# Coupled FitzHugh-Nagumo oscillators stepped in time, then two attention layers

A Trainium2 kernel in raw Bass, and a series of changes to it. Each change is traced through the code, then its result is given.

Each engine has its own block, and counting semaphores order accesses both across engines and within one engine. In the time loop GpSimd forms `drive`, ScalarE supplies tanh and squares, TensorE multiplies by the coupling matrix split into two fp16 parts, and VectorE runs four stages per step through `addend` and `reduced`. The tiles `Z[0]` to `Z[2]` hold q in their first `CB` columns and p in the second; stage 3 takes p from `Z[3]` and its q from `q4h`. The two attention layers then run per batch, with the front of the next batch woven into the back of the current one. VectorE's queue is strict FIFO, as the Trainium skill's page "PSUM — Partial Sum Buffer" states, and the kernel lets a wait on one instruction's increment cover the instructions ahead of it: the wait on `s_w[k]` stands for `cub` as well as `wv_`.

## The inputs

The reference program's inputs, by name, type and shape:

~~~text
x: float32 [8, 256, 512]
cond_2048: float32 [8, 512]
L0_cond_b: float32 [512]
L1_cond_coupling: float32 [512, 512]
L1_cond_bias: float32 [512]
L2_cond_Wq: float32 [16, 256, 16]
L2_cond_Wk: float32 [16, 256, 16]
L2_cond_Wv: float32 [16, 256, 16]
L2_cond_Wo: float32 [256, 256]
L3_cond_W_emb: float32 [512, 1024]
L3_cond_b_emb: float32 [1024]
L3_cond_g_norm: float32 [512]
L3_cond_W_qkv: float32 [512, 1536]
L3_cond_g_q: float32 [32]
L3_cond_g_k: float32 [32]
L3_cond_W_out: float32 [512, 512]
~~~

## The kernel

This version passes the check below. Parts that the changes do not touch are left out, as marked.

~~~python
from contextlib import ExitStack
import concourse.bass as bass
from concourse import mybir
F32 = mybir.dt.float32
F16 = mybir.dt.float16
I32 = mybir.dt.int32
ALU = mybir.AluOpType
ACT = mybir.ActivationFunctionType
AX = mybir.AxisListType
RMAX = bass.bass_isa.ReduceOp.max
P = 128
DT = 0.01
H = DT / 2
EPSILON, ALPHA, BETA, CLAMP = 0.08, 0.7, 0.8, 20.0
SHIFT = ALPHA / BETA
RMS_EPS = 1e-6
BIG = 3.0e38
class Signal:
    def __init__(self, sem, per, base=0):
        self.sem, self.per, self.base, self.n = sem, per, base, 0
    def by(self, ins):
        self.n += 1
        ins.then_inc(self.sem, 1)
        return self.n
    def wait(self, eng, turn, n):
        eng.wait_ge(self.sem, turn * self.per + (self.base + n))
def build(nc, x, cond, L0_b, coupling, L1_bias, Wq, Wk, Wv, Wo, W_emb, b_emb, g_norm, W_qkv, g_q, g_k,
          W_out, out):
    B, T, D = x.shape
    TAPS = cond.shape[0]
    C = D // P
    TC = T // P
    CB = C * B
    HEADS, DK = Wq.shape[0], Wq.shape[2]
    DH = g_q.shape[0]
    NH = D // DH
    HPC = P // DH
    SCALE2 = float(DK) ** -0.5
    SCALE3 = float(DH) ** -0.5
    assert (B, C, TC, TAPS, DK, DH) == (8, 4, 2, 8, 16, 32)
    with ExitStack() as ctx:
        def sb(name, shape, dt=F32):
            return ctx.enter_context(nc.sbuf_tensor(name, shape, dt))
        def sem(name):
            return ctx.enter_context(nc.semaphore(name))
        padded = sb("padded_x", [P, (T + TAPS - 1) * CB])
        drive = sb("drive", [P, T, CB])
        trace = sb("trace", [P, (T + 1) * CB])
        c_hi = sb("c_hi", [P, C, D], F16)
# ... lines 50 to 75 left out
        Z = [sb(f"stage{k}_qp", [P, 2 * CB]) for k in range(4)]
        tanh_hl = sb("tanh_hl", [P, C, 2 * B], F16)
        tanh_f = sb("tanh_f", [P, CB])
        qsq = sb("qsq", [P, CB])
        yv = sb("q_minus_beta_p", [P, CB])
        wv_ = sb("linear_part", [P, CB])
        cub = sb("cubic_part", [P, CB])
# ... lines 83 to 141 left out
        bank = [ctx.enter_context(nc.psum_tensor(f"bank{i}", [P, 512], F32)) for i in range(5)]
        psC = ctx.enter_context(nc.psum_tensor("psC", [P, 6, 256], F32))
        bank += [psC[:, 2 * i:2 * i + 2, :].rearrange("p a b -> p (a b)") for i in range(3)]
        HALF = CB // 2
        CH = C // 2
# ... lines 147 to 177 left out
        s_clip = sem("qp_clipped")
        s_p = [None] + [sem(f"stage{k}_p") for k in range(1, 4)]
        s_y = [sem(f"stage{k}_y") for k in range(3)]
        s_acc = [None, sem("stage1_acc"), sem("stage2_acc")]
        s_accd = sem("acc_plus_drive")
# ... lines 183 to 192 left out
        def r8(a):
            return a.rearrange("p (c b) -> p c b", b=B)
        def signal(name, per):
            return Signal(sem(name), per, 1)
# ... lines 197 to 217 left out
        S = tail_signals()
        MAX_ROW, KEY_SCORES, WEIGHTED, HEAD_TURNED, L2_OUT = 0, (2, 4), 6, 8, 10
        @block.sync
        def _(sp):
# ... lines 222 to 229 left out
            for r, v in ((13, g_q), (14, g_k)):
                sp.dma_start(rows[r:r + 1, :].rearrange("o (h d) -> o h d", d=DH),
                             one(v).unsqueeze(1).to_broadcast([1, NH, DH])).then_inc(s_lr, 16)
            with sp.Fori(0, B // 2) as i:
                for j in range(4):
                    sp.wait_ge(s_xt, i * 4 + 1)
                    sp.dma_start(xl[j], x[bass.ds(i * 2 + j // 2, 1), (j % 2) * P:(j % 2 + 1) * P, :]
                                 .rearrange("o t d -> (o t) d")).then_inc(s_xl[j], 16)
            sp.dma_start(wemb, W_emb.rearrange("(c p) n -> p c n", p=P)).then_inc(s_ld, 16)
# ... lines 239 to 245 left out
            def masks(f):
                S["st"].wait(sp, f, 0)
                row = cond[bass.ds(f, 1), :]
                sp.dma_start(hmask[:], row.to_broadcast([DK, D])).then_inc(S["hm"].sem, 16)
                sp.dma_start(k2t[32:33, :], row).then_inc(S["hm"].sem, 16)
            def store(b):
                for tc in range(TC):
                    S["res"].wait(sp, b, tc + 1)
                    sp.dma_start(out[bass.ds(b, 1), tc * P:(tc + 1) * P, :].rearrange("o t d -> (o t) d"),
                                 res[:, tc]).then_inc(S["stored"].sem, 16)
            masks(0)
            with sp.Fori(0, B - 1) as b:
                masks(b + 1)
                store(b)
# ... lines 260 to 262 left out
        def _(pool):
# ... lines 264 to 286 left out
            ch = Signal(s_pool, 6, 3)
            with pool.Fori(0, T) as t:
                ch.wait(pool, t, 0)
                win = padded[:, bass.ds(t * CB, TAPS * CB)]
                g.tensor_tensor(prod[:], win, taps[:].rearrange("p k c -> p (k c)"), ALU.mult).then_inc(s_pool, 1)
                g.tensor_tensor(xb[:], padded[:, bass.ds(t * CB + (TAPS - 1) * CB, CB)], conv_bias[:],
                                ALU.add).then_inc(s_pool, 1)
                ch.wait(pool, t, 2)
# ... lines 295 to 301 left out
                ch.wait(pool, t, 6)
                g.tensor_tensor(drive[:, bass.ds(t, 1), :].rearrange("p o c -> p (o c)"), dsum[:], h_sigma[:],
                                ALU.mult).then_inc(s_drv, 1)
            pool.wait_ge(s_prm, 1)
# ... lines 306 to 308 left out
            def batch_params(f):
                S["xnt"].wait(pool, f, 0)
                S["h2"].wait(pool, f, 0)
                S["par"].by(g.tensor_copy(par[:], params[:, bass.ds(f, 1), :].rearrange("p o c -> p (o c)")))
            def x3_rms(f):
                S["ms"].wait(pool, f, 1)
                S["r3"].by(g.tensor_tensor(r3[:], ms3[:], halves[:, 0:TC], ALU.pow))
            def back(b):
                S["x3"].wait(pool, b, 2)
                S["rs"].wait(pool, b, 0)
                S["keep"].by(g.tensor_tensor(x3k, x3, ones[:].unsqueeze(2).to_broadcast([P, TC, D]), ALU.mult))
                for i in range(4):
                    S["hm3"].wait(pool, b, i + 1)
                    S["hr"].by(g.tensor_tensor(hr[:, i], hms[:, i], halves[:], ALU.pow))
            batch_params(0)
            x3_rms(0)
            with pool.Fori(0, B - 1) as b:
                back(b)
                batch_params(b + 1)
# ... lines 328 to 330 left out
        def _(act):
            a = nc.scalar
            with act.Fori(0, B // 2) as i:
                for j in (1, 3):
                    act.wait_ge(s_xt, i * 4 + (j + 2))
                    bb, tc = i * 2 + j // 2, j % 2
                    dst = padded[:, (TAPS - 1 + tc * P) * CB:(TAPS - 1 + (tc + 1) * P) * CB] \
                        .rearrange("p (t c b) -> p b c t", c=C, b=B)
                    a.copy(dst[:, bass.ds(bb, 1)].rearrange("p o c t -> p (o c) t"),
                           bank[j][:].rearrange("p (c t) -> p c t", c=C)).then_inc(s_xe[1], 1)
            a.preload_act_table(ACT.Tanh)
            act.wait_ge(s_const, 1)
            scale = []
            for j in range(3):
                reg = act.alloc_register(f"tanh_scale{j}")
                act.reg_load(reg, cs[0:1, j:j + 1].bitcast(I32))
                scale.append(reg)
            with act.Fori(0, T) as t:
                step = act.snap(t + 1)
                for k in range(4):
                    src, s = ((q3, scale[2]), (Z[1][:, 0:CB], scale[0]), (Z[2][:, 0:CB], scale[0]),
# ... lines 352 to 358 left out
                    if k == 0:
                        act.wait_ge(s_clip, step)
                        a.activation(qsq[:], Z[0][:, 0:CB], ACT.Square, scale=scale[0]).then_inc(s_sq[0], 1)
                        a.activation(trace[:, bass.ds(t * CB, CB)], Z[0][:, 0:CB], ACT.Copy)
                    else:
                        a.activation(qsq[:], src, ACT.Square, scale=s).then_inc(s_sq[k], 1)
            act.wait_ge(s_clip, T + 1)
# ... lines 366 to 368 left out
            def x2_first(f):
                S["xtr"].wait(act, f, 1)
                S["x3"].wait(act, f, 0)
                S["x2"].by(a.copy(x2[:, 0], bank[6][:]))
            def queries_values(f):
                S["proj"].wait(act, f, 1)
                S["st"].wait(act, f, 0)
                S["qkv2"].by(a.activation(q2t[0:DK, :], bank[6][0:DK, :], ACT.Copy, scale=SCALE2))
                S["proj"].wait(act, f, 2)
                S["pv"].wait(act, f, 0)
                S["qkv2"].by(a.copy(v2[:, :, 0:DK], bank[7][:, 0:C * DK].rearrange("p (c k) -> p c k", c=C)))
            def max_row(f):
                S["mt"].wait(act, f, 1)
                S["mrow"].by(a.copy(q2t[64:65, :], bank[6][0:1, :]))
            def key_exps(f, n):
                for kc in (2 * n, 2 * n + 1):
                    S["st"].wait(act, f, kc + 1)
                    S["e2"].by(a.activation(e2[:, kc], bank[6 + kc % 2][:], ACT.Exp))
            def head_turned(f):
                S["h2t"].wait(act, f, 1)
                S["h2e"].by(a.copy(head2t[:], bank[7][0:DK, :]))
            def x3_squares(f):
                S["xnp"].wait(act, f, 0)
                for tc in range(TC):
                    S["x3"].wait(act, f, tc + 1)
                    S["ss"].by(a.activation(x3n[:, tc], x3[:, tc], ACT.Square, accum_out=ss3[:, tc:tc + 1]))
            def normed_turned(f, b):
                S["par"].wait(act, f, 1)
                if b is not None:
                    S["qkv"].wait(act, b, 6)
                for dc in range(C):
                    if dc % 2 == 0:
                        S["xnp"].wait(act, f, dc // 2 + 1)
                    S["xnt"].by(a.activation(xnt[:, dc], bank[6 + dc // 2][:, (dc % 2) * T:(dc % 2 + 1) * T],
                                             ACT.Identity, bias=par[:, 8 + dc:9 + dc], scale=par[:, 4 + dc:5 + dc]))
            def back(b, f):
                def squares(i):
                    S["qkv"].wait(act, b, i // 2 * 3 + i % 2 + 1)
                    if i >= 2:
                        S["hs"].wait(act, b, i - 1)
                    S["sqr"].by(a.activation(sqs[i % 2][:], bank[i // 2 * 3 + i % 2][:], ACT.Square))
                def values(tc):
                    S["qkv"].wait(act, b, tc * 3 + 3)
                    S["pv3"].wait(act, b, 0)
                    S["v3"].by(a.activation(v3h[:, tc], bank[tc * 3 + 2][:], ACT.Copy, scale=vscale[:, 0:1]))
# ... lines 414 to 430 left out
                def exps(h):
                    S["m3"].wait(act, b, h + 1)
                    if h >= 2:
                        S["et"].wait(act, b, h - 1)
                    for tc in range(TC):
                        e = a.activation(e3[h % 2][:, tc], bank[h % 2][:, tc * T:(tc + 1) * T], ACT.Exp,
                                         bias=negmax3[:, h % 2, tc:tc + 1],
                                         accum_out=den3[:, tc, h:h + 1])
                    S["e3"].by(e)
# ... lines 440 to 470 left out
            normed_turned(0, None)
            with act.Fori(0, B - 1) as b:
                back(b, b + 1)
            back(B - 1, None)
        @block.tensor
        def _(pe):
# ... lines 477 to 482 left out
            ins.then_inc(s_colp, 1)
            with pe.Fori(0, B // 2) as i:
                for j in range(4):
                    pe.wait_ge(s_xl[j], i * 16 + 16)
# ... lines 487 to 507 left out
            pe.wait_ge(s_chi, 2)
            with pe.Fori(0, T) as t:
                step = pe.snap(t + 1)
                for k in range(4):
                    def lows(x, y):
                        for kc in range(CH * x, CH * (x + 1)):
                            for m in range(CH):
                                mm(ps_prod[y][:, y, m * B:(m + 1) * B],
                                   c_lo[:, kc, (CH * y + m) * P:(CH * y + m + 1) * P], tanh_hl[:, kc, 0:B],
                                   start=(kc == 0 and m == 0), stop=False, skip_group_check=True)
                    def highs(x, y):
                        for m in range(CH):
                            for kc in range(CH * x, CH * (x + 1)):
                                both = tanh_hl[:, kc, :].rearrange("p (s b) -> p s b", s=2)
                                ins = mm(ps_prod[y][:, :, m * B:(m + 1) * B],
                                         c_hi[:, kc, (CH * y + m) * P:(CH * y + m + 1) * P], both,
                                         start=False, stop=(kc == C - 1 and m == CH - 1), skip_group_check=True)
                        return ins
# ... lines 526 to 539 left out
            def x2_turns(f):
                S["xnt"].wait(pe, f, 0)
                S["x2t"].wait(pe, f, 5)
                for tc in range(TC):
                    for c in range(C):
                        ins = tr(bank[6 + tc][:, c * P:(c + 1) * P], x2t[:, c, tc * P:(tc + 1) * P], ident[:])
                    S["xtr"].by(ins)
            def projections(f):
                S["x2"].wait(pe, f, 2)
                for tc in range(TC):
                    ins = mm(bank[6][:], wqk2[:, tc], x2[:, tc], start=(tc == 0), stop=(tc == TC - 1))
                S["proj"].by(ins)
                for c in range(C):
                    for tc in range(TC):
                        ins = mm(bank[7][:, c * DK:(c + 1) * DK], x2[:, tc, c * P:(c + 1) * P], wv2[:, tc],
                                 start=(tc == 0), stop=(tc == TC - 1))
                S["proj"].by(ins)
# ... lines 557 to 566 left out
            def max_row(f):
                S["mx"].wait(pe, f, 4)
                for qc in range(C):
                    ins = tr(bank[6][0:1, qc * P:(qc + 1) * P], negmax2[:, qc:qc + 1], ident[:])
                S["mt"].by(ins)
            def key_scores(f, n):
                if n == 0:
                    S["mrow"].wait(pe, f, 1)
                for kc in (2 * n, 2 * n + 1):
                    if kc >= 2:
                        S["e2"].wait(pe, f, kc - 1)
                    S["st"].by(mm(bank[6 + kc % 2][:], k2t[0:65, kc * P:(kc + 1) * P], q2t[0:65, :], start=True,
                                  stop=True))
            def weighted_values(f):
                S["e2"].wait(pe, f, 4)
                for qc in range(C):
                    for kc in range(C):
                        ins = mm(bank[6][:, qc * 17:(qc + 1) * 17], e2[:, kc, qc * P:(qc + 1) * P], v2[:, kc],
                                 start=(kc == 0), stop=(kc == C - 1))
                S["pv"].by(ins)
            def head_turned(f):
                S["h2"].wait(pe, f, 3)
                for qc in range(C):
                    ins = tr(bank[7][0:DK, qc * P:(qc + 1) * P], head2[:, qc], ident[:])
                S["h2t"].by(ins)
            def l2_out(f):
                S["h2e"].wait(pe, f, 1)
                for tc in range(TC):
                    S["o2"].by(mm(bank[6 + tc][:], wo_sum[:, tc * P:(tc + 1) * P], head2t[:], start=True, stop=True))
            def normed_turns(f):
                for dc in range(C):
                    for tc in range(TC):
                        S["x3n"].wait(pe, f, tc + 1)
                        ins = tr(bank[6 + dc // 2][:, (dc % 2) * T + tc * P:(dc % 2) * T + (tc + 1) * P],
                                 x3n[:, tc, dc * P:(dc + 1) * P], ident[:])
                    if dc % 2:
                        S["xnp"].by(ins)
            def back(b, f):
                def qkv(m):
                    tc, j = m // 3, m % 3
                    for dc in range(C):
                        ins = mm(bank[m][:], xnt[:, dc, tc * P:(tc + 1) * P], wqkv[:, dc, j * D:(j + 1) * D],
                                 start=(dc == 0), stop=(dc == C - 1))
                    S["qkv"].by(ins)
                def qk_turns(i):
                    S["qkn"].wait(pe, b, i + 1)
                    if i == 2:
                        S["v3l"].wait(pe, b, 1)
                    for c in range(C):
                        ins = tr(bank[i // 2 * 3 + i % 2][:, c * P:(c + 1) * P], qkn[i % 2][:, c * P:(c + 1) * P],
                                 ident[:])
                    S["qkp"].by(ins)
# ... lines 619 to 641 left out
                def scores(h):
                    c = h // HPC
                    if h >= 2:
                        S["e3"].wait(pe, b, h - 1)
                    for tc in range(TC):
                        ins = mm(bank[h % 2][:, tc * T:(tc + 1) * T], qth[h % HPC][:, c, tc * P:(tc + 1) * P],
                                 kt[:, c, :], start=True, stop=True)
                    S["s3"].by(ins)
                def turn(h):
                    S["e3"].wait(pe, b, h + 1)
                    if h >= 2:
# ... lines 653 to 659 left out
                def pv(h):
                    S["etl"].wait(pe, b, h + 1)
                    for tc in range(TC):
                        for n, (kc, e, vv) in enumerate((kc, e, vv) for e, vv in
                                                        ((e3t_lo, v3h), (e3t_hi, v3l), (e3t_hi, v3h))
                                                        for kc in range(TC)):
                            ins = mm(bank[4 + tc][:, h * DH:(h + 1) * DH], e[h % 2][:, kc, tc * P:(tc + 1) * P],
                                     vv[:, kc, h * DH:(h + 1) * DH], start=(n == 0), stop=(n == 3 * TC - 1))
                    S["pv3"].by(ins)
# ... lines 669 to 671 left out
                for h in range(NH):
                    if h + 2 < NH:
                        scores(h + 2)
                    if h >= 2:
                        pv(h - 2)
                    turn(h)
                    if f is not None:
                        if h == MAX_ROW:
# ... lines 680 to 699 left out
                S["ote"].wait(pe, b, 2)
                for tc in range(TC):
                    for dc in range(C):
                        ins = mm(bank[2 + tc][:], o_t[:, dc, tc * P:(tc + 1) * P], wout[:, dc], start=(dc == 0),
                                 stop=(dc == C - 1))
                    S["op"].by(ins)
            x2_turns(0)
            projections(0)
            query_scores(0, 0)
            query_scores(0, 1)
            max_row(0)
            key_scores(0, 0)
            key_scores(0, 1)
            weighted_values(0)
            head_turned(0)
            l2_out(0)
            normed_turns(0)
            with pe.Fori(0, B - 1) as b:
                back(b, b + 1)
            back(B - 1, None)
        @block.vector
        def _(dve):
            v = nc.vector
            STT = v.scalar_tensor_tensor
            chain = [0]
            def link(ins):
                chain[0] += 1
                ins.then_inc(s_vec0, 1)
                dve.wait_ge(s_vec0, chain[0])
            dve.wait_ge(s_lc, 16)
            v.tensor_reduce(cmax[:, 0:1], coup.rearrange("p c m -> p (c m)"), AX.X, ALU.max,
                            apply_absolute_value=True).then_inc(s_cm, 1)
            dve.wait_ge(s_colp, 1)
            v.tensor_copy(cols[:].rearrange("p c r -> p (c r)"), bank[4][:, 0:64]).then_inc(s_cols, 1)
            dve.wait_ge(s_cols, 1)
            dve.wait_ge(s_cma, 1)
            link(v.tensor_scalar(pow2[:, 0:1], cmax[:, 1:2], H, 2.0 ** -40, ALU.mult, ALU.max))
            link(v.tensor_scalar(pow2[:, 0:1], pow2[:, 0:1], 2.0 ** 60, None, ALU.min))
            link(v.tensor_scalar(ebits[:, 0:1], pow2[:, 0:1].bitcast(I32), 0x7F800000, None, ALU.bitwise_and))
            link(v.tensor_scalar(ebits[:, 1:2], ebits[:, 0:1], -1.0, float(254 << 23), ALU.mult, ALU.add))
            two_e, two_me = ebits[:, 0:1].bitcast(F32), ebits[:, 1:2].bitcast(F32)
            for n, (src, f) in enumerate(((two_e, 2.0 ** -14), (two_e, 2.0 ** -13), (two_e, 2.0 ** -14 / 3),
                                          (two_me, H * 2.0 ** 14), (two_me, CLAMP * 2.0 ** 14),
                                          (two_me, -CLAMP * 2.0 ** 14), (two_me, (CLAMP - SHIFT) * 2.0 ** 14),
                                          (two_me, (-CLAMP - SHIFT) * 2.0 ** 14), (two_me, -SHIFT * 2.0 ** 14),
                                          (two_e, 2.0 ** -14 / H))):
                v.tensor_scalar(cs[:, n:n + 1], src, f, None, ALU.mult)
            link(v.tensor_scalar(pow2[:, 1:2], two_me, 2.0 ** 14, None, ALU.mult))
            v.tensor_copy(taps[:].rearrange("p k (c b) -> p k c b", b=B),
                          cols[:, :, 0:TAPS].rearrange("p c k -> p k c").unsqueeze(3).to_broadcast([P, TAPS, C, B]))
            link(v.tensor_scalar(neg_bias[:], cols[:, :, 9], -1.0, SHIFT, ALU.mult, ALU.add))
            link(v.tensor_tensor(cmaxb[:], cols[:, :, 8], neg_bias[:], ALU.subtract))
            v.tensor_copy(r8(conv_bias[:]), cmaxb[:].unsqueeze(2).to_broadcast([P, C, B]))
            v.tensor_copy(h_sigma[:], cs[:, 3:4].to_broadcast([P, CB])).then_inc(s_par, 1)
            v.memset(upper[:], BIG)
            v.memset(lower[:], -BIG)
            link(v.tensor_scalar(r8(Z[0][:, 0:CB]), cols[:, :, 0:B], pow2[:, 1:2], None, ALU.mult))
            v.tensor_scalar(q3, Z[0][:, 0:CB], 3.0, None, ALU.mult)
            link(v.tensor_scalar(p3, Z[0][:, 0:CB], cs[:, 8:9], None, ALU.add))
            link(v.tensor_scalar(p3, p3, 3.0, None, ALU.mult))
            link(v.tensor_reduce(of_head[:], ident[:].rearrange("p (r j) -> p r j", j=DH), AX.X, ALU.add))
            link(v.tensor_scalar(gains[:, HPC:HPC + 1], cols[:, 0, 14:15], SCALE3, None, ALU.mult))
            link(v.tensor_scalar(gains[:, 0:HPC], of_head[:], cols[:, 0, 13:14], None, ALU.mult))
            v.tensor_reduce(fold[:], ident[:].rearrange("p (a j) -> p j a", j=DK), AX.X, ALU.add).then_inc(s_fold, 1)
            with dve.Fori(0, B // 2) as i:
                for j in (0, 2):
                    dve.wait_ge(s_xt, i * 4 + (j + 2))
                    bb, tc = i * 2 + j // 2, j % 2
                    dst = padded[:, (TAPS - 1 + tc * P) * CB:(TAPS - 1 + (tc + 1) * P) * CB] \
                        .rearrange("p (t c b) -> p b c t", c=C, b=B)
                    v.tensor_copy(dst[:, bass.ds(bb, 1)].rearrange("p o c t -> p (o c) t"),
                                  bank[j][:].rearrange("p (c t) -> p c t", c=C)).then_inc(s_xe[0], 1)
            for mc in range(C):
                dve.wait_ge(s_ct, mc + 1)
                link(v.tensor_scalar(coup_t[:, mc], bank[mc][:], H, pow2[:, 1:2], ALU.mult, ALU.mult))
                link(v.tensor_copy(c_hi[:, mc], coup_t[:, mc]))
                ins = v.tensor_tensor(c_lo[:, mc], coup_t[:, mc], c_hi[:, mc], ALU.subtract)
            ins.then_inc(s_chi, 1)
            dve.wait_ge(s_emb, 1)
            emb = bank[4][:, 64:64 + 2 * CB].rearrange("p (n b) -> p n b", b=B)
            pr = params[:].rearrange("p b n -> p n b")
            v.tensor_copy(pr[:, 0:4], cols[:, :, 0:B])
            bc = lambda r: cols[:, :, r:r + 1].to_broadcast([P, C, B])
            v.tensor_tensor(pr[:, 8:12], emb[:, 4:8], bc(12), ALU.add)
            link(v.tensor_tensor(pr[:, 4:8], emb[:, 0:4], bc(11), ALU.add))
            link(v.tensor_scalar(pr[:, 4:8], pr[:, 4:8], 1.0, None, ALU.add))
            v.tensor_tensor(pr[:, 4:8], pr[:, 4:8], bc(10), ALU.mult).then_inc(s_prm, 1)
            dve.wait_ge(s_prm, 1)
            dve.wait_ge(s_ld, 16 * 7)
            v.tensor_reduce(vmax[:, 0:1], params[:, :, 4:12], AX.XY, ALU.max,
                            apply_absolute_value=True)
            link(v.tensor_reduce(wvmax[:], wqkv[:, :, 2 * D:3 * D], AX.X, ALU.max, apply_absolute_value=True))
            v.tensor_reduce(vmax[:, 1:2], wvmax[:], AX.X, ALU.max).then_inc(s_vm, 1)
            dve.wait_ge(s_wos, 1)
            link(v.tensor_copy(wo_sum[:], bank[7][0:DK, 0:T]))
            v.tensor_scalar(q3, Z[0][:, 0:CB], 3.0, None, ALU.mult).then_inc(s_chi, 1)
            v.tensor_scalar(cs[:, 9:10], two_e, 2.0 ** -14 / H, None, ALU.mult).then_inc(s_const, 1)
            dve.wait_ge(s_chi, 2)
            dve.wait_ge(s_const, 1)
            for x in range(2):
                v.tensor_copy(yv[:, x:x + 1], q3[:, x:x + 1]).then_inc(s_q[0][x], 1)
            def reduced(k, x, step):
                if x == 0:
                    dve.wait_ge(s_b[k], step)
                dve.wait_ge(s_mm[k][x], step)
                v.tensor_reduce((Z[1], Z[2], q4h, sum3)[k][:, HALF * x:HALF * (x + 1)],
                                ps_half[x].rearrange("p s c -> p c s"), AX.X,
                                ALU.add).then_inc(s_q[(k + 1) % 4][x], 1)
            def clip_above(step):
                dve.wait_ge(s_q[0][0], step)
                dve.wait_ge(s_q[0][1], step)
                STT(unclipped[:], sum3[:], 1.0 / 3.0, upper[:], ALU.mult, ALU.min).then_inc(s_up, 1)
            def clip_below(step):
                dve.wait_ge(s_up, step)
                v.tensor_tensor(Z[0][:], unclipped[:], lower[:], ALU.max).then_inc(s_clip, 1)
            def low_part(k, x, step):
                dve.wait_ge(s_tf[k][x], step)
                c = slice(CH * x, CH * (x + 1))
                v.tensor_tensor(tanh_hl[:, c, B:2 * B], r8(tanh_f[:])[:, c], tanh_hl[:, c, 0:B],
                                ALU.subtract).then_inc(s_lo[k][x], 1)
            def addend(k, step, dr):
                q, p = Z[k][:, 0:CB], Z[k][:, CB:2 * CB]
                if k == 0:
                    clip_above(step)
                    low_part(0, 0, step)
                    clip_below(step)
                    low_part(0, 1, step)
                    dve.wait_ge(s_clip, step)
                    dve.wait_ge(s_drv, step)
                    v.tensor_tensor(q_hd[:], dr, q, ALU.add).then_inc(s_hd[0], 1)
                if k in (1, 2):
                    dve.wait_ge(s_q[k][0], step)
                    dve.wait_ge(s_q[k][1], step)
                    STT(yv[:], p, -BETA, q, ALU.mult, ALU.add).then_inc(s_y[k], 1)
                    low_part(k, 0, step)
                    if k == 1:
                        v.tensor_tensor(acc[:], Z[1][:], Z[0][:], ALU.subtract).then_inc(s_acc[1], 1)
                    else:
                        dve.wait_ge(s_acc[1], step)
                        STT(acc[:], Z[2][:], 2.0, acc[:], ALU.mult, ALU.add).then_inc(s_acc[2], 1)
                    low_part(k, 1, step)
                if k == 3:
                    dve.wait_ge(s_q[3][0], step)
                    dve.wait_ge(s_q[3][1], step)
                    dve.wait_ge(s_accd, step)
                    STT(acc_hd[:], q4h[:], 2.0, acc_d[:], ALU.mult, ALU.add).then_inc(s_hd[3], 1)
                    low_part(3, 0, step)
                    STT(acc[:, CB:2 * CB], p, 1.0 - H * EPSILON * BETA, acc[:, CB:2 * CB], ALU.mult,
                        ALU.add).then_inc(s_accp, 1)
                    low_part(3, 1, step)
                dve.wait_ge(s_sq[k], step)
                STT(cub[:], qsq[:], 3.0, q if k < 3 else q4h[:], ALU.subtract, ALU.mult)
                if k in (0, 3):
                    dve.wait_ge(s_hd[k], step)
                if k == 2:
                    dve.wait_ge(s_hd2, step)
                STT(wv_[:], p, -H, (q_hd, q_hd, q_hd2, acc_hd)[k][:], ALU.mult, ALU.add).then_inc(s_w[k], 1)
                if k == 0:
                    STT(yv[:], p, -BETA, q, ALU.mult, ALU.add).then_inc(s_y[0], 1)
                if k in (1, 2):
                    dve.wait_ge(s_y[k], step)
                    STT(Z[k + 1][:, CB:2 * CB], yv[:], (1, 1, 2)[k] * H * EPSILON, Z[0][:, CB:2 * CB],
                        ALU.mult, ALU.add).then_inc(s_p[k + 1], 1)
                if k == 3:
                    dve.wait_ge(s_accp, step)
                    STT(p3, q4h[:], 2 * H * EPSILON, acc[:, CB:2 * CB], ALU.mult, ALU.add)
                dve.wait_ge(s_w[k], step)
                STT(psC[:, 2:4, 0:HALF], cub[:].rearrange("p (x c) -> p x c", x=2), -(1, 1, 1, 2)[k] * H / 3,
                    wv_[:].rearrange("p (x c) -> p x c", x=2), ALU.mult, ALU.add).then_inc(s_b[k], 1)
                if k == 0:
                    dve.wait_ge(s_y[0], step)
                    STT(Z[1][:, CB:2 * CB], yv[:], H * EPSILON, Z[0][:, CB:2 * CB], ALU.mult,
                        ALU.add).then_inc(s_p[1], 1)
            def stages(step, dr):
                for k in range(3):
                    addend(k, step, dr)
                    reduced(k, 0, step)
                    if k == 0:
                        STT(q_hd2[:], Z[0][:, 0:CB], 0.5, dr, ALU.mult, ALU.add).then_inc(s_hd2, 1)
                    if k == 2:
                        dve.wait_ge(s_acc[2], step)
                        v.tensor_tensor(acc_d[:], dr, acc[:, 0:CB], ALU.add).then_inc(s_accd, 1)
                    reduced(k, 1, step)
                addend(3, step, dr)
            stages(1, drive[:, 0])
            for t_, (q_bound, p_bound) in ((upper, (cs[:, 4:5], cs[:, 6:7])), (lower, (cs[:, 5:6], cs[:, 7:8]))):
                link(v.tensor_copy(t_[:, 0:CB], q_bound.to_broadcast([P, CB])))
                link(v.tensor_copy(t_[:, CB:2 * CB], p_bound.to_broadcast([P, CB])))
            STEPS = 3
            assert (T - 1) % STEPS == 0
            with dve.Fori(0, (T - 1) // STEPS) as turn:
                first = dve.snap(turn * STEPS)
                step = dve.snap(first + 1)
                for i in range(STEPS):
                    reduced(3, 0, step)
                    reduced(3, 1, step)
                    step = dve.snap(first + (i + 2))
                    stages(step, drive[:, bass.ds(first + (i + 1), 1), :].rearrange("p o c -> p (o c)"))
            reduced(3, 0, T)
            reduced(3, 1, T)
            clip_above(T + 1)
            clip_below(T + 1)
            dve.wait_ge(s_vma, 2)
            link(v.tensor_scalar(vscale[:, 1:2], vmax[:, 2:3], (D ** 0.5 + 1) * 1.01 * D, vmax[:, 3:4], ALU.mult,
                                 ALU.mult))
            link(v.tensor_scalar(vscale[:, 1:2], vscale[:, 1:2], 2.0 ** -100, 2.0 ** 100, ALU.max, ALU.min))
            link(v.tensor_scalar(vbits[:, 0:1], vscale[:, 1:2].bitcast(I32), 0x7F800000, None, ALU.bitwise_and))
            link(v.tensor_scalar(vbits[:, 1:2], vbits[:, 0:1], -1.0, float(254 << 23), ALU.mult, ALU.add))
            v.tensor_scalar(vscale[:, 0:1], vbits[:, 1:2].bitcast(F32), 2.0 ** 14, None,
                            ALU.mult).then_inc(s_vs, 1)
            dve.wait_ge(s_vs, 1)
            dve.wait_ge(s_tr, 1)
            tr3 = trace[:, CB:(T + 1) * CB].rearrange("p (t c b) -> p b c t", c=C, b=B)
            dr3 = drive[:].rearrange("p t (c b) -> p b c t", b=B)
            def x2_features(f):
                S["hm"].wait(dve, f, 32)
                S["hm_done"].by(v.tensor_scalar(k2t[32:33, :], k2t[32:33, :], -1.0, 1.0, ALU.mult, ALU.add))
                S["hm_done"].wait(dve, f, 1)
                S["hm_done"].by(v.tensor_scalar(k2t[32:33, :], k2t[32:33, :], -1e30, None, ALU.mult))
                S["xtr"].wait(dve, f, 0)
                for c in range(C):
                    S["x2t"].by(v.tensor_scalar(x2t[:, c], dr3[:, bass.ds(f, 1), c].rearrange("p o t -> p (o t)"),
                                                cs[:, 9:10], neg_bias[:, c:c + 1], ALU.mult, ALU.add))
                S["x2t"].wait(dve, f, 4)
                S["x2t"].by(STT(x2t, tr3[:, bass.ds(f, 1)].rearrange("p o c t -> p (o c) t"), cs[:, 0:1], x2t,
                                ALU.mult, ALU.add))
            def x2_second(f):
                S["xtr"].wait(dve, f, 2)
                S["x2"].by(v.tensor_copy(x2[:, 1], bank[7][:]))
            def keys(f):
                S["proj"].wait(dve, f, 1)
                S["qkv2"].wait(dve, f, 1)
                S["hm"].wait(dve, f, 32)
                S["kk"].by(v.tensor_tensor(k2t[0:DK, :], bank[6][32:32 + DK, :], hmask[:], ALU.mult))
            def query_maxima(f, n):
                for qc in (2 * n, 2 * n + 1):
                    S["sc"].wait(dve, f, qc + 1)
                    S["mx"].by(v.tensor_reduce(negmax2[:, qc:qc + 1], bank[6 + qc % 2][:], AX.X, ALU.max, negate=True))
            def head(f):
                S["pv"].wait(dve, f, 1)
                O = bank[6][:, 0:C * 17].rearrange("p (c k) -> p c k", k=17)
                S["h2"].by(v.reciprocal(rden2[:], O[:, :, DK]))
                S["par"].wait(dve, f, 1)
                S["h2"].wait(dve, f, 1)
                S["h2"].by(v.tensor_tensor(rmask2[:], rden2[:], par[:, 0:C], ALU.mult))
                S["h2"].wait(dve, f, 2)
                S["h2"].by(v.tensor_tensor(head2[:], O[:, :, 0:DK], rmask2[:].unsqueeze(2).to_broadcast([P, C, DK]),
                                           ALU.mult))
            def x3_sum(f):
                S["keep"].wait(dve, f, 0)
                for tc in range(TC):
                    S["o2"].wait(dve, f, tc + 1)
                    S["x3"].by(v.tensor_tensor(x3[:, tc], bank[6 + tc][:], x2[:, tc], ALU.add))
            def x3_mean(f):
                S["ss"].wait(dve, f, 2)
                S["ms"].by(v.tensor_scalar(ms3[:], ss3[:], 1.0 / D, RMS_EPS, ALU.mult, ALU.add))
            def x3_normed(f):
                S["r3"].wait(dve, f, 1)
                S["xnp"].wait(dve, f, 0)
                for tc in range(TC):
                    S["x3n"].by(v.tensor_scalar(x3n[:, tc], x3[:, tc], r3[:, tc:tc + 1], None, ALU.mult))
            def back(b, f):
                def head_queries(tc):
                    S["qkt"].wait(dve, b, 3 * tc + 2)
                    for r in (2, 3):
                        S["qkt2"].by(v.tensor_scalar(qth[r][:, :, tc * P:(tc + 1) * P],
                                                     bank[tc * 3][:].rearrange("p (c t) -> p c t", c=C),
                                                     gains[:, r:r + 1], None, ALU.mult))
                def normed(i):
                    S["sqr"].wait(dve, b, i + 1)
                    S["hs"].by(v.tensor_reduce(hss[:, i], sqs[i % 2][:].rearrange("p (h d) -> p h d", d=DH), AX.X, ALU.add))
                    S["hs"].wait(dve, b, i + 1)
                    S["hm3"].by(v.tensor_scalar(hms[:, i], hss[:, i], 1.0 / DH, RMS_EPS, ALU.mult, ALU.add))
                    S["hr"].wait(dve, b, i + 1)
                    if i >= 2:
                        S["qkp"].wait(dve, b, i - 1)
                    S["qkn"].by(v.tensor_tensor(qkn[i % 2][:].rearrange("p (h d) -> p h d", d=DH),
                                                bank[i // 2 * 3 + i % 2][:].rearrange("p (h d) -> p h d", d=DH),
                                                hr[:, i].unsqueeze(2).to_broadcast([P, NH, DH]), ALU.mult))
                def values_low(tc):
                    S["v3"].wait(dve, b, tc + 1)
                    S["v3l"].by(STT(v3l[:, tc], bank[tc * 3 + 2][:], vscale[:, 0:1], v3h[:, tc], ALU.mult,
                                    ALU.subtract))
                if f is not None:
                    x2_features(f)
                    x2_second(f)
                normed(0)
                normed(1)
                values_low(0)
                if f is not None:
                    keys(f)
                normed(2)
                if f is not None:
                    query_maxima(f, 0)
                head_queries(0)
                normed(3)
                values_low(1)
                if f is not None:
                    query_maxima(f, 1)
                head_queries(1)
                def maxima(h):
                    S["s3"].wait(dve, b, h + 1)
                    S["m3"].by(v.tensor_reduce(negmax3[:, h % 2], bank[h % 2][:].rearrange("p (q k) -> p q k", k=T),
                                               AX.X, ALU.max, negate=True))
                maxima(0)
                maxima(1)
                for h in range(NH):
                    if h + 2 < NH:
                        maxima(h + 2)
                    S["eth"].wait(dve, b, h + 1)
                    if h >= 2:
                        S["pv3"].wait(dve, b, h - 1)
                    S["etl"].by(v.tensor_tensor(e3t_lo[h % 2][:].rearrange("p k t -> p (k t)"), bank[2 + h % 2][:],
                                                e3t_hi[h % 2][:].rearrange("p k t -> p (k t)"), ALU.subtract))
                    if f is not None:
                        if h == WEIGHTED + 1:
                            head(f)
                        if h == L2_OUT + 1:
                            x3_sum(f)
                        if h == L2_OUT + 3:
                            x3_mean(f)
                        if h == L2_OUT + 4:
                            x3_normed(f)
                S["e3"].wait(dve, b, NH)
                S["rd"].by(v.tensor_scalar(den3[:], den3[:], vscale[:, 0:1], None, ALU.mult))
                S["rd"].wait(dve, b, 1)
                S["rd"].by(v.reciprocal(rden3[:], den3[:]))
                S["rd"].wait(dve, b, 2)
# ... lines 1028 to 1049 left out
            x3_normed(0)
            with dve.Fori(0, B - 1) as b:
                back(b, b + 1)
            back(B - 1, None)
        for name, signal_ in S.items():
            assert name in ("hm", "stored") or signal_.n == 2 * signal_.per, name
_INS = ["x", "cond_2048", "L0_cond_b", "L1_cond_coupling", "L1_cond_bias", "L2_cond_Wq", "L2_cond_Wk", "L2_cond_Wv",
        "L2_cond_Wo", "L3_cond_W_emb", "L3_cond_b_emb", "L3_cond_g_norm", "L3_cond_W_qkv", "L3_cond_g_q",
        "L3_cond_g_k", "L3_cond_W_out"]
def kernel(**inputs):
    import numpy as np
    import concourse.bacc as bacc
    from concourse import mybir
    from concourse.bass_utils import run_bass_kernel_spmd
    nc = bacc.Bacc("TRN2", target_bir_lowering=False, num_devices=1)
    arrays, args = {}, []
    for name in _INS:
        a = np.ascontiguousarray(inputs[name])
        arrays[f"in_{name}"] = a
        args.append(nc.dram_tensor(f"in_{name}", a.shape, mybir.dt.from_np(a.dtype), kind="ExternalInput").ap())
    args.append(nc.dram_tensor("out", inputs["x"].shape, mybir.dt.float32, kind="ExternalOutput").ap())
# ... lines 1071 to 1074 left out
~~~

## The check

Each version is built for the chip and then run in the instruction-level simulator with its race detector on. The run must end, and the outputs must be finite and agree with the reference within bounds. A version can fail by a data race (a PSUM bank conflict among them), a semaphore race, a deadlock, NaN or inf, wrong values, a read of memory that it has not written, or a refusal by the build. The simulator fills memory that was never written with NaN and refuses most reads of bytes that still belong to an earlier tile.

## Change 1, to the kernel above

~~~diff
--- before.py
+++ after.py
@@ -827,6 +827,7 @@
                     dve.wait_ge(s_clip, step)
                     dve.wait_ge(s_drv, step)
                     v.tensor_tensor(q_hd[:], dr, q, ALU.add).then_inc(s_hd[0], 1)
+                    STT(yv[:], p, -BETA, q, ALU.mult, ALU.add).then_inc(s_y[0], 1)
                 if k in (1, 2):
                     dve.wait_ge(s_q[k][0], step)
                     dve.wait_ge(s_q[k][1], step)
~~~

The change adds, right after the `q_hd` add in `addend` for `k == 0`, a second copy of the instruction that writes `yv` and increments `s_y[0]`, and keeps the later one. Two things are to be checked: whether both writes of `yv` are ordered against each other and every read of it, and whether `s_y[0]` reaching `step` means that the `yv` that `Z[1]` needs is complete.

In stage 0 VectorE's queue now holds `q_hd`, the added `yv` write, `cub`, `wv_`, the kept `yv` write, `psC` and `Z[1]`. Between the two `yv` writes stand only the waits on `s_sq[0]` and `s_hd[0]`. ScalarE's Square raises `s_sq[0]`; in the kernel above `yv` is written behind that wait, so the increment cannot depend on it. `q_hd` raises `s_hd[0]`, one place ahead of the added write. Neither wait covers the added write, so the kept write of `yv` is unordered against it, already in step 1.

`s_y[0]` gains two per step, while `dve.wait_ge(s_y[0], step)` counts one. In step 1 the added write alone satisfies it, so the read of `yv` for `Z[1]` is not ordered behind the kept write. That second fault comes later in the queue than the clash of the two writes.

Both copies store the same numbers from the same `p` and `q`, so a chip would not be harmed. The simulator's race rule is broken.

Verdict: it fails with a data race.

Result: the version failed with a data race.

~~~text
RaceCondition: Single-core race (core 0)
WRITE(q_minus_beta_p) without proper synchronization with prior op WRITE(q_minus_beta_p) which is DVE instruction #71, but this WRITE is only synchronized with DVE instructions through #70.
Prior Instruction I-2459 : DVE TensorScalarPtr out=[dt.float32@q_minus_beta_p_set:[[32, 128], [1, 32]]] in=[dt.float32@stage0_qp_set+32:[[64, 128], [1, 32]], -0.8, dt.float32@stage0_qp_set:[[64, 128], [1, 32]]] op0=AluOpType.mult reverse0=False op1=AluOpType.add reverse1=False apply_transpose=False is_tensor_scalar_addr=False is_scalar_tensor_tensor=True is_tensor_tensor_scan=False negate_second_output=False  update:S[stage0_y]++1
[cut]
~~~

## Change 2, to the kernel above

~~~diff
--- before.py
+++ after.py
@@ -827,6 +827,7 @@
                     dve.wait_ge(s_clip, step)
                     dve.wait_ge(s_drv, step)
                     v.tensor_tensor(q_hd[:], dr, q, ALU.add).then_inc(s_hd[0], 1)
+                    STT(yv[:], p, -BETA, q, ALU.mult, ALU.add).then_inc(s_y[0], 1)
                 if k in (1, 2):
                     dve.wait_ge(s_q[k][0], step)
                     dve.wait_ge(s_q[k][1], step)
@@ -854,9 +855,7 @@
                 if k == 2:
                     dve.wait_ge(s_hd2, step)
                 STT(wv_[:], p, -H, (q_hd, q_hd, q_hd2, acc_hd)[k][:], ALU.mult, ALU.add).then_inc(s_w[k], 1)
-                if k == 0:
-                    STT(yv[:], p, -BETA, q, ALU.mult, ALU.add).then_inc(s_y[0], 1)
-                if k in (1, 2):
+                if k < 3:
                     dve.wait_ge(s_y[k], step)
                     STT(Z[k + 1][:, CB:2 * CB], yv[:], (1, 1, 2)[k] * H * EPSILON, Z[0][:, CB:2 * CB],
                         ALU.mult, ALU.add).then_inc(s_p[k + 1], 1)
@@ -866,10 +865,6 @@
                 dve.wait_ge(s_w[k], step)
                 STT(psC[:, 2:4, 0:HALF], cub[:].rearrange("p (x c) -> p x c", x=2), -(1, 1, 1, 2)[k] * H / 3,
                     wv_[:].rearrange("p (x c) -> p x c", x=2), ALU.mult, ALU.add).then_inc(s_b[k], 1)
-                if k == 0:
-                    dve.wait_ge(s_y[0], step)
-                    STT(Z[1][:, CB:2 * CB], yv[:], H * EPSILON, Z[0][:, CB:2 * CB], ALU.mult,
-                        ALU.add).then_inc(s_p[1], 1)
             def stages(step, dr):
                 for k in range(3):
                     addend(k, step, dr)
@@ -885,16 +880,12 @@
             for t_, (q_bound, p_bound) in ((upper, (cs[:, 4:5], cs[:, 6:7])), (lower, (cs[:, 5:6], cs[:, 7:8]))):
                 link(v.tensor_copy(t_[:, 0:CB], q_bound.to_broadcast([P, CB])))
                 link(v.tensor_copy(t_[:, CB:2 * CB], p_bound.to_broadcast([P, CB])))
-            STEPS = 3
-            assert (T - 1) % STEPS == 0
-            with dve.Fori(0, (T - 1) // STEPS) as turn:
-                first = dve.snap(turn * STEPS)
-                step = dve.snap(first + 1)
-                for i in range(STEPS):
-                    reduced(3, 0, step)
-                    reduced(3, 1, step)
-                    step = dve.snap(first + (i + 2))
-                    stages(step, drive[:, bass.ds(first + (i + 1), 1), :].rearrange("p o c -> p (o c)"))
+            with dve.Fori(0, T - 1) as t:
+                step = dve.snap(t + 1)
+                after = dve.snap(t + 2)
+                reduced(3, 0, step)
+                reduced(3, 1, step)
+                stages(after, drive[:, bass.ds(t + 1, 1), :].rearrange("p o c -> p (o c)"))
             reduced(3, 0, T)
             reduced(3, 1, T)
             clip_above(T + 1)
~~~

The change moves the stage-0 `yv` write up behind `q_hd`, merges the `Z[1]` write into the `k < 3` branch ahead of the `psC` write, and replaces the three-step loop by a one-step loop. Two things are to be checked: whether the `yv` and `Z[1]` writes stay ordered with all their readers, and whether `step`, `after` and the `drive` index give each semaphore wait its right count.

Stage 0 writes `yv` behind the wait on `s_clip`, which covers `Z[0]`. The last reader of `yv` is the previous step's `Z[3]` write; the `psC` write behind it raises `s_b[2]`, awaited in `reduced`. In step 1, `clip_above` awaits the two start-up copies into `yv`. `Z[1]` follows `dve.wait_ge(s_y[k], step)`, with one increment per step. Stage 1 reads `Z[1]` and rewrites `yv` only after `s_q[1][0]` and `s_q[1][1]`, raised by `reduced` calls queued behind the `Z[1]` write. Its reads of `Z[1]` precede the `psC` write whose `s_b[1]` is awaited before the next step. Both buffers stay ordered.

`T` is 256. The old loop made 85 turns of 3 and the new one makes 255 trips, with `t` equal to `turn * STEPS + i`. Each trip passes `t + 1` to `reduced`, and `t + 2` with drive index `t + 1` to `stages`, the same sequence. `s_q[0][x]` starts at 1 and reaches `t + 2` before `clip_above` asks for it; GpSimd's increment `t + 2` of `s_drv` delivers index `t + 1`.

Verdict: it passes the check.

Result: the version passed the check.

## Change 3, to the kernel above

~~~diff
--- before.py
+++ after.py
@@ -827,6 +827,7 @@
                     dve.wait_ge(s_clip, step)
                     dve.wait_ge(s_drv, step)
                     v.tensor_tensor(q_hd[:], dr, q, ALU.add).then_inc(s_hd[0], 1)
+                    STT(yv[:], p, -BETA, q, ALU.mult, ALU.add).then_inc(s_y[0], 1)
                 if k in (1, 2):
                     dve.wait_ge(s_q[k][0], step)
                     dve.wait_ge(s_q[k][1], step)
@@ -854,22 +855,16 @@
                 if k == 2:
                     dve.wait_ge(s_hd2, step)
                 STT(wv_[:], p, -H, (q_hd, q_hd, q_hd2, acc_hd)[k][:], ALU.mult, ALU.add).then_inc(s_w[k], 1)
-                if k == 0:
-                    STT(yv[:], p, -BETA, q, ALU.mult, ALU.add).then_inc(s_y[0], 1)
-                if k in (1, 2):
+                if k < 3:
                     dve.wait_ge(s_y[k], step)
                     STT(Z[k + 1][:, CB:2 * CB], yv[:], (1, 1, 2)[k] * H * EPSILON, Z[0][:, CB:2 * CB],
                         ALU.mult, ALU.add).then_inc(s_p[k + 1], 1)
-                if k == 3:
+                else:
                     dve.wait_ge(s_accp, step)
                     STT(p3, q4h[:], 2 * H * EPSILON, acc[:, CB:2 * CB], ALU.mult, ALU.add)
                 dve.wait_ge(s_w[k], step)
                 STT(psC[:, 2:4, 0:HALF], cub[:].rearrange("p (x c) -> p x c", x=2), -(1, 1, 1, 2)[k] * H / 3,
                     wv_[:].rearrange("p (x c) -> p x c", x=2), ALU.mult, ALU.add).then_inc(s_b[k], 1)
-                if k == 0:
-                    dve.wait_ge(s_y[0], step)
-                    STT(Z[1][:, CB:2 * CB], yv[:], H * EPSILON, Z[0][:, CB:2 * CB], ALU.mult,
-                        ALU.add).then_inc(s_p[1], 1)
             def stages(step, dr):
                 for k in range(3):
                     addend(k, step, dr)
~~~

The change moves the stage-0 `yv` write up behind `q_hd`, writes `Z[1]` in a shared `k < 3` branch before the `psC` write, and makes the `k == 3` case its `else`. Two things are to be checked: whether `s_y[0]` is incremented once per step, before the wait that guards `Z[1]`, and whether earlier reads of `yv` and `Z[1]` are complete before the moved writes.

`addend(0, ...)` holds one instruction that increments `s_y[0]`: the `yv` write behind `q_hd`. `stages` runs once ahead of the loop and 85 times 3 inside it, so after the write of step n the count is n. The `k < 3` branch waits for n with that write ahead of it in the queue, so the wait neither passes early nor sticks. Its factor `(1, 1, 2)[0]` gives the `H * EPSILON` of the removed line, `s_p[1]` still gains one, and `else` takes only `k` equal to 3.

`yv` was last read by the previous step's `Z[3]` write. The `psC` write queued behind it raises `s_b[2]`, which `reduced(2, 0, step)` awaits; in step 1, `clip_above` awaits the start-up copies through `s_q[0]`. The p half of `Z[1]` was last read by stage 1's `yv`, `acc` and `wv_`, all ahead of the `psC` write whose `s_b[1]` is awaited. The next stage 1 reads `Z[1]` and rewrites `yv` only after `s_q[1][0]` and `s_q[1][1]`, raised behind the moved `Z[1]` write. Every access stays ordered.

Verdict: it passes the check.

Result: the version passed the check.
